# A change to a kernel

A Trainium2 kernel in raw Bass for eight cores. Each change is traced through the code before it is run; then its result is given, and at the end why.

## The inputs

From the reference program:

~~~python
kernel_name = 'mk_macaron_d1_jaxref_r8_2299a0'
~~~

The reference program's inputs, by name, type and shape, before any split over the cores:

~~~text
L0_attn_x: float32 [4, 1024, 128]
L0_attn_Wq: float32 [128, 128]
L0_attn_bq: float32 [128]
L0_attn_Wk: float32 [128, 128]
L0_attn_bk: float32 [128]
L0_attn_Wv: float32 [128, 128]
L0_attn_bv: float32 [128]
L0_attn_Wo: float32 [128, 128]
L0_attn_bo: float32 [128]
L0_ffn_Wg: float32 [128, 8]
L0_ffn_bg: float32 [8]
L0_ffn_W1: float32 [8, 128, 512]
L0_ffn_b1: float32 [8, 512]
L0_ffn_W2: float32 [8, 512, 128]
L0_ffn_b2: float32 [8, 128]
~~~

## The kernel

This version passes the check below. Parts that the changes do not touch are left out, as marked.

~~~python
from contextlib import ExitStack
import numpy as np
import concourse.bass as bass
import concourse.mybir as mybir
F32 = mybir.dt.float32
F32R = mybir.dt.float32r
U32 = mybir.dt.uint32
ALU = mybir.AluOpType
ACT = mybir.ActivationFunctionType
AX = mybir.AxisListType
P = 128
D = 128
B, S = 4, 1024
CORES = 8
CORES_PER_SEQ = CORES // B
OWN = S // CORES_PER_SEQ
TILES = S // P
EPS = 1e-5
E = 8
F = 512
HC = F // P
CH = 512
CT = CH // P
W_RING = 4
H_RING = 2
C_RING = 4
SPLIT_AHEAD = 3
GATE_AT = 1
BIASES = E * HC + E
BUSY_FFN = 5, 12
BUSY_LOGITS, BUSY_HIDDEN = 3, 2
BUSY = {("max", 0, 2): 5, ("turn_xn",): 6, ("max", 0, 4): 2, ("max", 0, 5): 4, ("place", 0): 6, ("turn_max",): 2}
BUSY |= {("max", 1, n): 1 for n in range(8)}
BUSY_DEN = 13
OWN_FIRST = 2
UNIT = 2
LAG = 2
H, DH = 16, 8
HG = 4
G = H // HG
SLOT = P // HG
ROWS = SLOT // DH
PARTS = ROWS - 1
SUM_ROW = 1
KT = S // P
QT = OWN // P
HALF = 512
PAIR = 2
RING = 7
QUERY, KEY, QUERY_SWAPPED, KEY_SWAPPED, VALUE = range(5)
MATS = 5
ATT_LOADS = 5 + G
SCALE = 1.0 / float(np.sqrt(DH))
C_ID, C_IOTA = 0, P
C_MB2 = P + CT * E
C_SLOT = C_MB2 + 1
C_END = C_SLOT + HG
def wait(eng, sem, n):
    if n > 0:
        eng.wait_ge(sem, n)
def three_pass(pe, out, lhs, rhs, start, stop, passes=range(3)):
    pairs = ((0, 0), (1, 0), (0, 1))
    for n in passes:
        a, b = pairs[n]
        ins = pe.matmul(out, lhs[a], rhs[b], start=start and n == 0, stop=stop and n == len(pairs) - 1)
    return ins
class Scope:
    def __init__(self, nc, ctx, tag):
        self.nc, self.ctx, self.tag = nc, ctx, tag
    def sb(self, name, shape, dt=F32):
        return self.ctx.enter_context(self.nc.sbuf_tensor(f"{self.tag}_{name}", shape, dt))
    def psum(self, name, shape):
        return self.ctx.enter_context(self.nc.psum_tensor(f"{self.tag}_{name}", shape, F32))
    def sem(self, name):
        return self.ctx.enter_context(self.nc.semaphore(f"{self.tag}_{name}"))
# ... lines 76 to 86 left out
        self.ones_row = k.sb("ones_row", [1, P])
# ... lines 88 to 90 left out
        self.xn_t = self.turned[:, 0:2, :]
# ... lines 92 to 95 left out
        self.xn_others = self.region[:, 3 * F:4 * F]
        self.att_w_raw = self.region[:, (W_RING // 2) * 2 * F:][:, 0:MATS * D].rearrange("p (m d) -> p m d", m=MATS)
        self.att_w = [k.sb(f"att_w_{p}", [P, MATS, D], F32R) for p in ("hi", "lo")]
        self.wo = k.sb("wo", [P, G, D])
        self.b_qk = k.sb("b_qk", [P, MATS])
        self.b_v = k.sb("b_v", [1, D])
# ... lines 102 to 130 left out
def part(h):
    return slice(h * OWN, (h + 1) * OWN)
def att_statistics(dve, kept, h):
    base = 2 * QT * h
    for t in range(QT):
        at = slice(h * OWN + t * P, h * OWN + (t + 1) * P)
        dve.bn_stats(kept.att_stats[:, t, :], kept.x_all[:, at]).then_inc(kept.ln_step, 1)
    dve.wait_ge(kept.ln_step, base + QT)
    for t in range(QT):
        dve.bn_aggr(kept.att_mean_var[:, t, :], kept.att_stats[:, t, :]).then_inc(kept.ln_step, 1)
    dve.wait_ge(kept.ln_step, base + 2 * QT)
    dve.tensor_scalar(kept.att_var_eps[:, :], kept.att_mean_var[:, :, 1], EPS, None, ALU.add).then_inc(kept.var_ready, 1)
def att_root(pool, kept, h):
    pool.wait_ge(kept.var_ready, h + 1)
    pool.tensor_tensor(kept.att_rstd[:, :], kept.att_var_eps[:, :], kept.half_power[:, :], ALU.pow).then_inc(kept.rstd_ready, 1)
def att_normalise(dve, kept, h):
    dve.wait_ge(kept.rstd_ready, h + 1)
    for t in range(QT):
        at = slice(h * OWN + t * P, h * OWN + (t + 1) * P)
        dve.tensor_scalar(kept.xn[:, t, :], kept.x_all[:, at], kept.att_mean_var[:, t, 0:1],
                          kept.att_rstd[:, t:t + 1], ALU.subtract, ALU.mult).then_inc(kept.xn_ready, 1)
def project(pe, kept, out, m, h):
    if h == 1:
        return pe.matmul(out, kept.att_w_raw[:, m, :], kept.xn_others, start=True, stop=True)
    return three_pass(pe, out, [w[:, m, :] for w in kept.att_w], [kept.xn_t[:, p, part(h)] for p in range(2)], True, True)
# ... lines 156 to 158 left out
    for table, (out, bank, w) in enumerate(((a, made, m), (b, swapped, m + 2))):
# ... lines 160 to 169 left out
def keep_busy(pe, out, left, right, n):
    for _ in range(n):
        pe.matmul(out, left, right, start=True, stop=True)
def slot_rows(kept, n):
    return kept.cst[:, C_SLOT:C_SLOT + HG].unsqueeze(2).to_broadcast([P, HG, n])
def fill_spread(pool, kept):
    pool.memset(kept.spread[:, :].bitcast(F32), 0.0).then_inc(kept.spread_filled, 1)
    pool.wait_ge(kept.spread_filled, 1)
    out = kept.spread[:, ROWS:].rearrange("p (j c) -> p j c", j=HG)[:, :, 0:SLOT:ROWS]
    pool.tensor_copy(out, kept.ident[:, 0:HG * DH].rearrange("p (j d) -> p j d", j=HG)).then_inc(kept.spread_filled, 1)
def spread(kept, j, r):
    return kept.spread[:, j * P + ROWS - r:(j + 1) * P + ROWS - r]
def place_queries(sp, kept, out, g, done):
    rows = slice(g * P // ROWS, (g + 1) * P // ROWS)
    for r, p in enumerate((kept.high, kept.high, kept.low)):
        sp.dma_start(out[r::ROWS, :].bitcast(F32), p[QUERY][rows, :].bitcast(F32)).then_inc(done, 16)
def place_keys(sp, kept, out, g, j, h, done, low_waited=None):
    rows = slice((g * HG + j) * DH, (g * HG + j + 1) * DH)
    for r, p in ((0, kept.high), (2, kept.high), (1, kept.low)):
        if p is kept.low and low_waited is not None:
            sp.wait_ge(*low_waited)
        sp.dma_start(out[j * SLOT + r:(j + 1) * SLOT:ROWS, j, :].bitcast(F32),
                     p[KEY][rows, part(h)].bitcast(F32)).then_inc(done, 16)
def ffn_phase(nc, tag, kept, n_tokens, ffn, first, c_dram, out_dram):
    NCH = n_tokens // CH
    LAST = NCH * E - 1
    x_all, ident, w_hi, w_lo, xn_t = kept.x_all, kept.ident, kept.w_hi, kept.w_lo, kept.xn_t
    iota = kept.cst[:, C_IOTA:C_IOTA + CT * E].rearrange("p (t e) -> p t e", e=E)
    with ExitStack() as ctx:
# ... lines 199 to 232 left out
        def own_pair(n):
            return h_ps[:, 2 * n:2 * n + 2, :]
# ... lines 235 to 271 left out
        LOADS = 4
        FILLED = 4 * first
# ... lines 274 to 278 left out
        def t_use(what, k):
            return t_uses.index((what, k))
        UNITS = HC // UNIT
        def unit(n):
            return slice(n * UNIT, (n + 1) * UNIT)
        def added(i):
            k, e = divmod(i, E)
            return k * (E - 1) + e
        def tokens(k):
            return slice(k * CH, (k + 1) * CH)
        def bodies(body):
            for k in range(NCH):
                body(k, first_chunk=k == 0, last=k == NCH - 1)
# ... lines 292 to 294 left out
            def store_rows(k):
                sp.wait_ge(t_drained, t_use("gate", k - 1) + 1)
                sp.dma_start(c_dram[k], c_rows[:, :]).then_inc(c_stored, 16)
                sp.wait_ge(c_stored, 16 * (k + 1))
            def widen(i):
                k, e = divmod(i, E)
                if i >= C_RING:
                    sp.wait_ge(y_scaled, i - C_RING + 1)
                sp.dma_start(c_wide[:, i % C_RING, :], c_dram[k][e, :].partition_broadcast(P)).then_inc(c_copied[i % C_RING], 16)
# ... lines 304 to 361 left out
            def root(k):
                pool.wait_ge(var_ready, k + 1)
                pool.tensor_tensor(rstd[:, :], var_eps[:, :], kept.half_power[:, :], ALU.pow).then_inc(rstd_ready, 1)
            def exponential(k):
                pool.wait_ge(shift_ready, 2 * (k + 1))
                pool.tensor_tensor(e_logit[:, :, :], kept.e_base[:, :, :], shifted[:, :, :], ALU.pow).then_inc(exp_ready, 1)
# ... lines 368 to 379 left out
            def step(ins):
                ins.then_inc(dve_step, 1)
                steps[0] += 1
            def settled():
                dve.wait_ge(dve_step, steps[0])
            def layernorm_stats(k):
                for t in range(CT):
                    step(dve.bn_stats(stats[:, t, :], x_all[:, k * CH + t * P:k * CH + (t + 1) * P]))
                settled()
                for t in range(CT):
                    step(dve.bn_aggr(mean_var[:, t, :], stats[:, t, :]))
                settled()
                dve.tensor_scalar(var_eps[:, :], mean_var[:, :, 1], EPS, None, ALU.add).then_inc(var_ready, 1)
            def layernorm_apply(k):
                dve.wait_ge(rstd_ready, k + 1)
                for t in range(CT):
                    dve.tensor_scalar(xn[:, t, :], x_all[:, k * CH + t * P:k * CH + (t + 1) * P], mean_var[:, t, 0:1],
                                      rstd[:, t:t + 1], ALU.subtract, ALU.mult).then_inc(xn_ready, 1)
            def transposed_low(k):
                dve.wait_ge(xhi_ready, k + 1)
                dve.tensor_tensor(xn_t[:, 1, tokens(k)], xn_whole[:, :], xn_t[:, 0, tokens(k)].bitcast(F32),
                                  ALU.subtract).then_inc(xlo_ready, 1)
            def wide(ap, n=E):
                return ap.unsqueeze(2).to_broadcast([P, CT, n])
            def gate_shift(k):
                dve.wait_ge(g_filled, k + 1)
                for t in range(CT):
                    step(dve.max(top[:, t, :], g_ps[:, t, :]))
                settled()
                dve.tensor_tensor(shifted[:, :, 0:E], g_ps[:, :, :], wide(top[:, :, 0]), ALU.subtract).then_inc(shift_ready, 1)
                dve.tensor_tensor(shifted[:, :, E], top[:, :, 1], top[:, :, 0], ALU.subtract).then_inc(shift_ready, 1)
            def gate_places(k):
                for t in range(CT):
                    step(dve.max_index(top_at[:, t, :], top[:, t, :], g_ps[:, t, :]))
                settled()
                dve.tensor_copy(top_atf[:, :, :], top_at[:, :, 0:2]).then_inc(logit_read, 1)
                dve.wait_ge(logit_read, k + 1)
                step(dve.tensor_tensor(hit[:, :, :, :], iota.unsqueeze(2).to_broadcast([P, CT, 2, E]),
                                       top_atf[:, :, :].unsqueeze(3).to_broadcast([P, CT, 2, E]), ALU.is_equal))
            def gate_weights(k):
                dve.wait_ge(exp_ready, k + 1)
                settled()
                step(dve.tensor_reduce(e_sum[:, :], e_logit[:, :, 0:E], AX.X, ALU.add))
                step(dve.tensor_scalar(e_two[:, :], e_logit[:, :, E], 1.0, None, ALU.add))
                step(dve.tensor_tensor(second_part[:, :, :], hit[:, :, 1, :], wide(e_logit[:, :, E]), ALU.mult))
                settled()
                step(dve.scalar_tensor_tensor(denominator[:, :], e_sum[:, :], 1e-8, e_two[:, :], ALU.mult, ALU.add))
                step(dve.tensor_tensor(numerator[:, :, :], hit[:, :, 0, :], second_part[:, :, :], ALU.add))
                settled()
                step(dve.reciprocal(reciprocal[:, :], denominator[:, :]))
                settled()
            def gate_combine(k):
                dve.tensor_tensor(comb[:, :, :], numerator[:, :, :], wide(reciprocal[:, :]), ALU.mult).then_inc(comb_ready, 1)
            def scale_result(i):
                k, e = divmod(i, E)
                dve.wait_ge(c_copied[i % C_RING], 16 * (i // C_RING + 1))
                dve.wait_ge(w2_done, i + 1)
                out = y_sum[:, k, :] if e == 0 else y_part[:, i % 2, :]
                dve.scalar_tensor_tensor(out, y_ps[:, i % 2, :], kept.b_col[:, E * HC + e:E * HC + e + 1],
                                         c_wide[:, i % C_RING, :], ALU.add, ALU.mult).then_inc(y_scaled, 1)
            def sum_result(i):
                k, e = divmod(i, E)
                if e == 0:
                    return
                dve.wait_ge(y_scaled, i + 1)
                wait(dve, y_added, added(i - 1))
                dve.tensor_tensor(y_sum[:, k, :], y_sum[:, k, :], y_part[:, i % 2, :], ALU.add).then_inc(y_added, 1)
            def hidden_low(i, n):
                dve.wait_ge(hi_ready, UNITS * i + (n + 1))
                wait(dve, w2_done, i - 1)
                c = unit(n)
                dve.tensor_tensor(h_lo[:, i % 2, c], h[:, i % H_RING, c], h_hi[:, i % 2, c].bitcast(F32),
                                  ALU.subtract).then_inc(lo_ready, 1)
            def add_result(k):
                n = t_use("y", k)
                dve.wait_ge(t_filled, n + 1)
                dve.tensor_tensor(x_all[:, tokens(k)], x_all[:, tokens(k)], t_ps[:, :], ALU.add).then_inc(t_drained, 1)
            def split(e):
                if e < SPLIT_AHEAD:
                    dve.wait_ge(w_high_act, e + 1)
                else:
                    dve.wait_ge(w_loaded[e % W_RING], 32 * (e // W_RING + 1))
                    dve.tensor_copy(w_hi[:, e, :], w_raw[:, e % W_RING, :]).then_inc(w_high, 1)
                    dve.wait_ge(w_high, e - SPLIT_AHEAD + 1)
                dve.tensor_tensor(w_lo[:, e, :], w_raw[:, e % W_RING, :], w_hi[:, e, :].bitcast(F32),
                                  ALU.subtract).then_inc(w_split, 1)
# ... lines 466 to 536 left out
            def own_maximum(n):
                dve.wait_ge(own_max_filled, n + 1)
                dve.tensor_reduce(kept.neg_max_part[:, 0, 2 * n:2 * n + 2, 0], own_pair(n), AX.X, ALU.max,
                                  negate=True).then_inc(own_max_read, 1)
# ... lines 541 to 553 left out
        def _(act):
            def transposed_high(k, n):
                act.wait_ge(t_filled, n + 1)
                wait(act, xlo_ready, k)
                wait(act, g_filled, k)
                act.activation(xn_whole[:, :], t_ps[:, :], ACT.Copy).then_inc(t_drained, 1)
                act.wait_ge(t_drained, n + 1)
                act.activation(xn_t[:, 0, tokens(k)], xn_whole[:, :], ACT.Copy).then_inc(xhi_ready, 1)
            def gate_out(k, n):
                act.wait_ge(t_filled, n + 1)
                wait(act, c_stored, 16 * k)
                act.activation(c_rows[:, :], t_ps[0:E, :], ACT.Copy, scale=0.5).then_inc(t_drained, 1)
            def gelu(k, e, n):
                i = k * E + e
                if i >= H_RING:
                    act.wait_ge(lo_ready, UNITS * (i - H_RING) + n + 1)
                for c in range(n * UNIT, (n + 1) * UNIT):
                    act.wait_ge(h_filled, first + HC * i + (c + 1))
                    act.activation(h[:, i % H_RING, c, :], h_ps[:, c, :], ACT.Gelu_apprx_tanh,
                                   bias=kept.b_col[:, e * HC + c:e * HC + c + 1]).then_inc(gelu_done, 1)
            def hidden_high(i, n):
                act.wait_ge(gelu_done, HC * i + (n + 1) * UNIT)
                wait(act, w2_done, i - 1)
                act.activation(h_hi[:, i % 2, unit(n)], h[:, i % H_RING, unit(n)], ACT.Copy).then_inc(hi_ready, 1)
            def weights_high(e):
                act.wait_ge(w_loaded[e % W_RING], 32)
                act.activation(w_hi[:, e, :], w_raw[:, e, :], ACT.Copy).then_inc(w_high_act, 1)
# ... lines 581 to 591 left out
            def body(k, first_chunk, last):
                for e in range(E):
# ... lines 594 to 596 left out
                    for n in range(UNITS):
# ... lines 598 to 600 left out
                        if first and last and (e, n) == (4, UNITS - 1):
                            act.wait_ge(t_filled, t_use("att_xn", NCH) + 1)
                            act.activation(xn_t[:, 0, part(0)], t_ps[:, :], ACT.Copy).then_inc(kept.xhi_ready, 1)
                        if i > 0:
                            hidden_high(i - 1, n)
# ... lines 606 to 613 left out
        def _(pe):
            def turn(n, ins_of):
                wait(pe, t_drained, n)
                for t in range(CT):
                    ins = ins_of(t)
                ins.then_inc(t_filled, 1)
            def turn_xn(k, n):
                def tile(t):
                    pe.wait_ge(xn_ready, CT * k + t + 1)
                    return pe.transpose(t_ps[:, t * P:(t + 1) * P], xn[:, t, :], ident)
                turn(n, tile)
            def logit_bias(k):
                wait(pe, logit_read, k)
                pe.matmul(g_ps[:, :, :], kept.ones_row[:, :], kept.bg_row[:, :].unsqueeze(1).to_broadcast([1, CT, E]),
                          start=True, stop=False)
            def logits(k, n):
                pe.wait_ge(t_drained, n + 1)
                for t in range(CT):
                    ins = pe.matmul(g_ps[:, t, :], xn_whole[:, t * P:(t + 1) * P], kept.wg[:, :], start=False, stop=t == CT - 1)
                ins.then_inc(g_filled, 1)
            def turn_gate(k, n):
                pe.wait_ge(comb_ready, k + 1)
                turn(n, lambda t: pe.transpose(t_ps[0:E, t * P:(t + 1) * P], comb[:, t, :], ident))
            def turn_result(k):
                pe.wait_ge(y_added, added(k * E + E - 1))
                turn(t_use("y", k), lambda t: pe.transpose(t_ps[:, t * P:(t + 1) * P], y_sum[:, k, t * P:(t + 1) * P], ident))
            def first_product(k, e):
                i = k * E + e
                def block(c, passes):
                    at = slice(c * P, (c + 1) * P)
                    return three_pass(pe, h_ps[:, c, :], [w_hi[:, e, at], w_lo[:, e, at]],
                                      [xn_t[:, p, tokens(k)] for p in range(2)], True, True, passes)
# ... lines 646 to 650 left out
                for c in range(HC):
                    if i > 0:
                        pe.wait_ge(gelu_done, HC * i + (c + 1 - HC))
                    block(c, range(2, 3) if c in ahead else range(3)).then_inc(h_filled, 1)
            def second_product(i):
                e = i % E
                wait(pe, y_scaled, i - 1)
                for c in range(HC):
                    if c % UNIT == 0:
                        pe.wait_ge(lo_ready, UNITS * i + c // UNIT + 1)
                    at = slice(F + c * P, F + (c + 1) * P)
                    ins = three_pass(pe, y_ps[:, i % 2, :], [w_hi[:, e, at], w_lo[:, e, at]],
                                     [h_hi[:, i % 2, c, :], h_lo[:, i % 2, c, :]], c == 0, c == HC - 1)
                ins.then_inc(w2_done, 1)
# ... lines 665 to 681 left out
            def body(k, first_chunk, last):
                for e in range(E):
# ... lines 684 to 698 left out
                    if first and last and e in (5, 6):
                        m, what = ((KEY, "att_key"), (QUERY, "att_query"))[e - 5]
                        pe.wait_ge(kept.att_w_split, 2)
                        pe.wait_ge(t_drained, t_use(what, NCH))
                        wait(pe, logit_read, NCH)
                        wait(pe, swapped_read, e - 5)
                        project(pe, kept, t_ps[:, :], m, 0).then_inc(t_filled, 1)
                        project(pe, kept, g_bank[:, :], m + 2, 0).then_inc(swapped_filled, 1)
                    if i >= LAG:
                        second_product(i - LAG)
# ... lines 709 to 713 left out
            def own_maximum(n):
                if n == 0:
                    pe.wait_ge(kept.query_placed[0], 16 * PARTS)
                    pe.wait_ge(gelu_done, HC * NCH * E)
                    pe.wait_ge(kept.own_placed[0], 16 * PARTS)
                for q in (2 * n, 2 * n + 1):
                    ins = pe.matmul(h_ps[:, q, :], kept.first_query[:, q * P:(q + 1) * P], kept.own_keys[:, 0, :],
                                    start=True, stop=True)
                ins.then_inc(own_max_filled, 1)
# ... lines 723 to 729 left out
def attention_phase(nc, tag, kept):
    x_all, ident = kept.x_all, kept.ident
    with ExitStack() as ctx:
        ph = Scope(nc, ctx, tag)
        BLOCKS = OWN // SLOT
        DEN_STEPS = 4
        SLOTS = (RING + 1) // 2
# ... lines 737 to 758 left out
        values_filled = ph.sem("values_filled")
        pro_filled = ph.sem("pro_filled")
# ... lines 761 to 775 left out
        out_done = ph.sem("out_done")
        UNITS = HG * QT * 2
        PAIRS = HG // PAIR
        POS = PAIRS * KT
        EXPS = PAIR * POS
        def unit(u):
            j, rest = divmod(u, 2 * QT)
            return j, rest // 2, rest % 2
        PAIRS_OF_MAX = HG * QT // 2
        start = [("max", 0, 2), ("max", 0, 3), ("turn_xn",), ("max", 0, 4), ("project",), ("max", 0, 5)]
        start += [("max", 0, 6), ("place", 0), ("place", 1), ("max", 0, 7), ("values",)]
        start += [("max", 1, n) for n in range(PAIRS_OF_MAX)] + [("turn_max",)]
        readers = {"project": 2, "place": 2, "values": 2}
        start_slot = {}
        for u in start:
            after_values = len(start_slot) > start.index(("values",))
            n = len(start_slot)
            start_slot[u] = (0, 1, 3)[(n - start.index(("values",)) - 1) % 3] if after_values else n % SLOTS
        def start_banks(u):
            return all_ps[:, 2 * start_slot[u]:2 * start_slot[u] + 2, :]
        def start_drained(u):
            return pro_drained[start_slot[u]]
        def start_count(u):
            return sum(readers.get(v[0], 1) for v in start[:start.index(u) + 1] if start_slot[v] == start_slot[u])
        def start_place(u):
            return [v for v in start if v != ("values",)].index(u) + 1
        def placed(t):
            return 16 * PARTS * (0, 1, 3, 5)[t]
        S_RING = RING // 2
        A_RING = RING - S_RING
        SUMS_AT = 1
        DEN_AT = range(2, 2 + DEN_STEPS)
        OUTPUT_AT, LAST_OUTPUT_AT = 9, POS - 1
        TURN_AT = POS - 2
        TURN, OUTPUT = UNITS, UNITS + 1
        a_uses = [[[] for p in range(POS)] for g in range(G)]
        coming = [(t, u) for t in range(1, G) for u in range(UNITS)]
        for g in range(G - 1):
            for p in range(POS):
                at_once = 3 - p % 2 if g == 0 and p < 12 else 2
                if g == G - 2 and not coming:
                    at_once = 0
                a_uses[g][p] = [coming.pop(0) for n in range(at_once)]
            a_uses[g][TURN_AT].append((g + 1, TURN))
            if g > 0:
                a_uses[g][OUTPUT_AT].append((g, OUTPUT))
        assert not coming
        EARLY = 2
        a_order = [use for g in range(G) for p in range(POS) for use in a_uses[g][p]]
        def place(t, u):
            return a_order.index((t, u))
        def a_bank(n):
            return ring_ps[:, n % A_RING, :]
        def s_bank(n):
            return ring_ps[:, A_RING + n % S_RING, :]
        WIDE = RING // PAIR
        def wide_bank(p):
            return ring_ps[:, p % WIDE * PAIR:(p % WIDE + 1) * PAIR, :]
        def out_tile(s, q):
            if s == G - 1:
                return ring_ps[:, q, 0:D]
            bank = a_bank(place(s + 1, OUTPUT)) if s < G - 2 else ring_ps[:, RING - 1, :]
            return bank[:, q * D:(q + 1) * D]
        def wait_output(eng, s):
            if s < G - 2:
                eng.wait_ge(a_filled, place(s + 1, OUTPUT) + 1)
            else:
                eng.wait_ge(out_done, s - (G - 2) + 1)
        block = ctx.enter_context(nc.Block())
        @block.sync
        def _(sp):
# ... lines 847 to 856 left out
            for g in range(G):
                t = g + 2
                for j in range(HG):
                    if t < G:
                        if t < len(keys):
                            sp.wait_ge(key_filled[t], 2 * HG)
                        else:
                            sp.wait_ge(s_filled, EXPS * (t - len(keys) + 1))
                        sp.wait_ge(key_placed[j], placed(t - 1))
                        for h in range(2):
# ... lines 867 to 871 left out
        def _(pool):
# ... lines 873 to 875 left out
            for h in range(2):
                at = slice(h * QT, (h + 1) * QT)
                pool.memset(value[:, at, :, :], 0.0).then_inc(value_filled, 1)
                pool.wait_ge(value_filled, 2 * h + 1)
                pool.memset(value[:, at, :, SUM_ROW:SUM_ROW + 1], 1.0).then_inc(value_filled, 1)
            pool.memset(max_cols[:, :, :], 0.0).then_inc(filled, 1)
            def fill(out):
                pool.memset(out.bitcast(F32), 0.0).then_inc(key_zeroed, 1)
            pool.wait_ge(kept.low_ready[KEY], 2)
            fill(keys[2][1])
            for u in (("project",), ("values",)):
                pool.wait_ge(start_drained(u), start_count(u))
            fill(keys[2][0])
            pool.wait_ge(key_zeroed, 2)
            for j in range(HG):
                for n in range(2):
                    pool.memset(keys[2][n][j * SLOT:(j + 1) * SLOT, j, :].bitcast(F32), 1.0).then_inc(key_filled[2], 1)
            pool.wait_ge(key_filled[2], 2 * HG)
            x = x_all[:, part(0)].rearrange("p (t d) -> p t d", d=D)
            pool.tensor_tensor(x, x, kept.b_o[:, :].unsqueeze(1).to_broadcast([P, QT, D]), ALU.add).then_inc(bo_added, 1)
            for s in range(G - 1):
                pool.wait_ge(den_step, DEN_STEPS * (s + 1))
                pool.tensor_tensor(head_sum[:, s % 2, :], head_sum[:, s % 2, :], den_back[:, :], ALU.mult).then_inc(head_scaled, 1)
        @block.vector
        def _(dve):
            def start_maximum(h, n):
                u = ("max", h, n)
                j, q = divmod(2 * n, QT)
                dve.wait_ge(pro_filled, start_place(u))
                dve.tensor_reduce(neg_max_part[:, h, q:q + 2, j], start_banks(u), AX.X, ALU.max,
                                  negate=True).then_inc(start_drained(u), 1)
            def maximum(t, u):
                n = place(t, u)
                if u == 0:
                    dve.wait_ge(max_ready, t)
                dve.wait_ge(a_filled, n + 1)
                j, q, h = unit(u)
                dve.tensor_reduce(neg_max_part[:, h, q, j:j + 1], a_bank(n), AX.X, ALU.max,
                                  negate=True).then_inc(a_drained, 1)
            cols = max_cols[:, :, :].rearrange("p q (j c) -> p q j c", c=SLOT)
            def max_columns(t):
                for out in (neg_max[:, :, :], cols[:, :, :, ROWS - 1].bitcast(F32R)):
                    dve.tensor_tensor(out, neg_max_part[:, 0], neg_max_part[:, 1], ALU.min).then_inc(max_joined, 1)
                dve.wait_ge(max_joined, 2 * (t + 1))
                dve.tensor_tensor(cols[:, :, :, 2 * ROWS - 1], neg_max[:, :, :], cols[:, :, :, ROWS - 1],
                                  ALU.subtract).then_inc(max_ready, 1)
            def queries_with_max(t, bank, drained):
                dve.tensor_tensor(query_max[:, t % 2, :], query[t % 2][:, :].bitcast(F32), bank, ALU.add).then_inc(drained, 1)
            def den(s, n):
# ... lines 925 to 932 left out
                elif n == 1:
                    ins = dve.reciprocal(den_r[:, :], block_sum[:, :, SUM_ROW])
                elif n == 2:
                    ins = dve.tensor_copy(blocks, den_r[:, :].unsqueeze(2).to_broadcast([P, BLOCKS, SLOT]))
                elif n == 3:
                    wait(dve, head_scaled, s)
                    ins = dve.transpose(den_back[:, :], blocks.rearrange("p b c -> p (b c)"))
                ins.then_inc(den_step, 1)
            att_statistics(dve, kept, 1)
            start_maximum(0, 2)
            att_normalise(dve, kept, 1)
            start_maximum(0, 3)
            start_maximum(0, 4)
            u = ("project",)
            rotate(dve, kept, KEY, 1, start_banks(u)[:, 0, :], start_banks(u)[:, 1, :],
                   [(pro_filled, start_place(u))] * 2, [(start_drained(u), start_count(u) - 1), (start_drained(u), start_count(u))])
            for n in range(5, PAIRS_OF_MAX):
                start_maximum(0, n)
            for n in range(PAIRS_OF_MAX):
                start_maximum(1, n)
            for n in range(PAIRS_OF_MAX - 3, PAIRS_OF_MAX):
                dve.wait_ge(start_drained(("max", 1, n)), start_count(("max", 1, n)))
            dve.wait_ge(filled, 1)
            max_columns(0)
            for n in range(EARLY):
                maximum(*a_uses[0][0][n])
            u = ("turn_max",)
            dve.wait_ge(pro_filled, start_place(u))
            queries_with_max(0, start_banks(u)[:, 0, :], start_drained(u))
            def add_output(bank, done):
                dve.wait_ge(bo_added, 1)
                dve.tensor_tensor(x_all[:, part(0)], x_all[:, part(0)], bank, ALU.add).then_inc(done, 1)
            for g in range(G):
                for p in range(POS):
                    for t, u in a_uses[g][p][EARLY if (g, p) == (0, 0) else 0:]:
                        n = place(t, u)
                        if u < UNITS:
                            maximum(t, u)
                        elif u == TURN:
                            dve.wait_ge(a_filled, n + 1)
                            queries_with_max(t, a_bank(n), a_drained)
                        else:
                            dve.wait_ge(a_filled, n + 1)
                            add_output(a_bank(n), a_drained)
                        if u == UNITS - 1:
                            dve.wait_ge(a_drained, place(t, u) + 1)
                            max_columns(t)
                    if p in DEN_AT and g > 0:
# ... lines 981 to 989 left out
            for at in tiles:
                dve.tensor_tensor(head_sum[:, s % 2, at], o_ps[:, at], den_back[:, at], ALU.mult).then_inc(head_scaled, 1)
            dve.wait_ge(out_added, 1)
            for q, at in enumerate(tiles):
                dve.wait_ge(out_done, q + 2)
                dve.tensor_tensor(x_all[:, at], x_all[:, at], out_tile(s, q), ALU.add).then_inc(out_added, 1)
        @block.scalar
        def _(act):
            act.activation(den_r[0:1, 0:1], kept.ones_row[0:1, 0:1], ACT.Exp).then_inc(exp_loaded, 1)
            u = ("turn_xn",)
            act.wait_ge(pro_filled, start_place(u))
            act.activation(kept.xn_others, start_banks(u)[:, 0, :], ACT.Copy).then_inc(start_drained(u), 1)
            for h in range(2):
                act.activation(keys[1][h], slot_rows(kept, OWN), ACT.Copy).then_inc(key_filled[1], 1)
            def take_keys(j):
                u = ("place", j // 2)
                act.wait_ge(pro_filled, start_place(u))
                act.wait_ge(kept.max_rows_filled, 1)
                act.activation(keys[0][1][:, j, :], start_banks(u)[:, j % 2, :], ACT.Identity,
                               bias=kept.max_rows[:, j:j + 1]).then_inc(start_drained(u), 1)
            def take_values(h):
                u = ("values",)
                act.wait_ge(values_filled, h + 1)
                act.wait_ge(value_filled, 2 * (h + 1))
                act.activation(value[:, h * QT:(h + 1) * QT, :, 0::ROWS],
                               start_banks(u)[:, h, :].rearrange("p (t h d) -> p t h d", t=QT, h=H), ACT.Copy).then_inc(start_drained(u), 1)
            for j in range(HG):
                take_keys(j)
            for h in range(2):
                take_values(h)
            def take_sums(s):
                act.wait_ge(o_done, KT * (s + 1))
                if s >= 2:
                    wait_output(act, s - 2)
                act.activation(head_sum[:, s % 2, :], o_ps[:, :], ACT.Copy).then_inc(sum_ready, 1)
            for g in range(G):
                for p in range(POS):
                    k, pair = divmod(p, PAIRS)
                    wait(act, o_done, g * KT + (k - 1))
                    if g < G - 1:
                        for n in range(PAIR):
                            act.wait_ge(s_filled, g * EXPS + (PAIR * p + n + 1))
                            act.activation(prob[:, k % 2, pair * PAIR + n, :], s_bank(g * EXPS + PAIR * p + n), ACT.Exp,
                                           scale=SCALE).then_inc(exp_done, 1)
                    else:
                        heads = slice(pair * PAIR, (pair + 1) * PAIR)
                        act.wait_ge(s_filled, g * EXPS + (PAIR * p + PAIR))
                        act.activation(prob[:, k % 2, heads, :], wide_bank(p), ACT.Exp,
                                       scale=SCALE).then_inc(exp_done, PAIR)
                    if p == SUMS_AT and g > 0:
                        take_sums(g - 1)
        @block.tensor
        def _(pe):
            def busy(out, n):
                keep_busy(pe, out, kept.w_hi[:, 0, 0:P], kept.w_hi[:, 0, 0:OWN], n)
            def make(u):
                first, second = start_banks(u)[:, 0, :], start_banks(u)[:, 1, :]
                wait(pe, start_drained(u), start_count(u) - readers.get(u[0], 1))
                busy(first, BUSY.get(u, 0))
                if u[0] == "turn_xn":
                    pe.wait_ge(kept.xn_ready, 2 * QT)
                    for t in range(QT):
                        ins = pe.transpose(first[:, t * P:(t + 1) * P], kept.xn[:, t, :], ident)
                elif u[0] == "project":
                    pe.wait_ge(start_drained(("turn_xn",)), start_count(("turn_xn",)))
                    project(pe, kept, first, KEY, 1)
                    ins = project(pe, kept, second, KEY_SWAPPED, 1)
                elif u[0] == "place":
                    heads = (2 * u[1], 2 * u[1] + 1)
                    pe.wait_ge(kept.spread_filled, 2)
                    pe.wait_ge(kept.high_ready[KEY], 2)
                    for j in heads:
                        for r in (0, 2):
                            pe.matmul((first, second)[j % 2], spread(kept, j, r), kept.high[KEY][:, part(1)], start=r == 0, stop=False)
                    pe.wait_ge(kept.low_ready[KEY], 2)
                    for j in heads:
                        ins = pe.matmul((first, second)[j % 2], spread(kept, j, 1), kept.low[KEY][:, part(1)], start=False, stop=True)
                elif u[0] == "max":
                    j, q = divmod(2 * u[2], QT)
                    if q == 0:
                        if u[1] == 0:
                            pe.wait_ge(own_placed[j], 16 * PARTS)
                        else:
                            placing = ("place", j // 2)
                            pe.wait_ge(start_drained(placing), start_count(placing) - 1 + j % 2)
                    for n, out in enumerate((first, second)):
                        ins = pe.matmul(out, query[0][:, (q + n) * P:(q + n + 1) * P], keys[0][u[1]][:, j, :], start=True, stop=True)
                elif u[0] == "turn_max":
                    pe.wait_ge(max_ready, 1)
                    for q in range(QT):
                        ins = pe.transpose(first[:, q * P:(q + 1) * P], max_cols[:, q, :], ident)
                ins.then_inc(pro_filled, 1)
            def value_tile(n):
                h, t = divmod(n, QT)
                u = ("values",)
                wait(pe, start_drained(u), start_count(u) - readers["values"])
                out = start_banks(("values",))[:, h, t * D:(t + 1) * D]
                at = slice(n * P, (n + 1) * P)
                if h == 1:
                    pe.matmul(out, kept.xn_others[:, t * P:(t + 1) * P], kept.att_w_raw[:, VALUE, :], start=True, stop=False)
                else:
                    three_pass(pe, out, [kept.xn_t[:, p, at] for p in range(2)], [w[:, VALUE, :] for w in kept.att_w], True, False)
                ins = pe.matmul(out, kept.ones_row[:, :], kept.b_v[:, :], start=False, stop=True)
                if t == QT - 1:
                    ins.then_inc(values_filled, 1)
            def maximum(t, u):
                n = place(t, u)
                j, q, h = unit(u)
                wait(pe, a_drained, n - A_RING + 1)
                if u == 0:
                    pe.wait_ge(query_placed[t % 2], 16 * PARTS * (t // 2 + 1))
                if (q, h) == (0, 0):
                    pe.wait_ge(key_placed[j], placed(t))
                pe.matmul(a_bank(n), query[t % 2][:, q * P:(q + 1) * P], keys[t % len(keys)][h][:, j, :],
                          start=True, stop=True).then_inc(a_filled, 1)
            def turn_max(t):
                n = place(t, TURN)
                wait(pe, a_drained, n - A_RING + 1)
                pe.wait_ge(max_ready, t + 1)
                for q in range(QT):
                    ins = pe.transpose(a_bank(n)[:, q * P:(q + 1) * P], max_cols[:, q, :], ident)
                ins.then_inc(a_filled, 1)
            def take(g, p, n):
                for t, u in a_uses[g][p][n:n + 1]:
                    if u < UNITS:
                        maximum(t, u)
                    elif u == TURN:
                        turn_max(t)
                    else:
                        output(t - 1)
            def score(g, p, n):
                k, pair = divmod(p, PAIRS)
                i = PAIR * p + n
                if i == 0:
                    if g == 0:
                        pe.wait_ge(start_drained(("values",)), start_count(("values",)))
                        pe.wait_ge(start_drained(("turn_max",)), start_count(("turn_max",)))
                    else:
                        pe.wait_ge(a_drained, place(g, TURN) + 1)
                if g < G - 1:
                    wait(pe, exp_done, g * EXPS + i - S_RING + 1)
                    out = s_bank(g * EXPS + i)
                else:
                    if n == 0:
                        pe.wait_ge(exp_done, g * EXPS + PAIR * max(p - WIDE + 1, 0))
                    out = wide_bank(p)[:, n, :]
                pe.matmul(out, keys[g % len(keys)][k // QT][:, pair * PAIR + n, k % QT * P:(k % QT + 1) * P], query_max[:, g % 2, :],
                          start=True, stop=True).then_inc(s_filled, 1)
            def sums(g, k):
                pe.wait_ge(exp_done, g * EXPS + HG * (k + 1))
                if k == 0:
                    wait(pe, sum_ready, g)
                for j in range(HG):
                    ins = pe.matmul(o_ps[j * SLOT:(j + 1) * SLOT, :], value[:, k, g * HG + j, :], prob[:, k % 2, j, :],
                                    start=k == 0, stop=k == KT - 1)
                ins.then_inc(o_done, 1)
            def output(s):
                if s < G - 2:
                    pe.wait_ge(a_drained, place(s + 1, OUTPUT) - A_RING + 1)
                for q in range(QT):
                    pe.wait_ge(head_scaled, s + 1 + (q if s == G - 1 else 0))
                    ins = pe.matmul(out_tile(s, q), head_sum[:, s % 2, q * P:(q + 1) * P], kept.wo[:, s, :],
                                    start=True, stop=True)
                    if s == G - 1 or q == QT - 1:
                        ins.then_inc(out_done if s >= G - 2 else a_filled, 1)
            for u in start[:-1]:
                if u != ("values",):
                    make(u)
                if u[0:2] == ("max", 1):
                    value_tile(u[2])
            for n in range(EARLY):
                u = ("max", 1, PAIRS_OF_MAX - 2)
                pe.wait_ge(start_drained(u), start_count(u))
                take(0, 0, n)
            make(start[-1])
            for g in range(G):
                for p in range(POS):
                    k, pair = divmod(p, PAIRS)
                    for n in range(PAIR):
                        score(g, p, n)
                        if (g, p) != (0, 0) or n >= EARLY:
                            take(g, p, n)
                    for n in range(PAIR, len(a_uses[g][p])):
                        take(g, p, n)
                    if p == 0 and g > 0:
                        sums(g - 1, KT - 1)
                    if k >= 1 and pair == PAIRS - 1:
                        sums(g, k - 1)
                    if (g, p) == (G - 1, LAST_OUTPUT_AT):
                        output(g - 1)
            sums(G - 1, KT - 1)
            busy(ring_ps[:, RING - 2, :], BUSY_DEN)
            output(G - 1)
def program(nc, a, out):
    with ExitStack() as ctx:
        kept = Kept(nc, ctx)
        c_dram = [nc.dram_tensor(f"combine_weights{n}", (E, CH), F32, kind="Internal").ap() for n in range(3)]
        ffn_phase(nc, "ffn1", kept, S, a, True, c_dram[0:2], None)
        attention_phase(nc, "attn", kept)
        ffn_phase(nc, "ffn2", kept, OWN, a, False, c_dram[2:], out)
def constants():
    c = np.zeros((P, C_END), np.float32)
    c[:, C_ID:C_ID + P] = np.eye(P)
    c[:, C_IOTA:C_IOTA + CT * E] = np.tile(np.arange(E), CT)
    c[:, C_MB2] = np.arange(P) // E == 1
    c[:, C_SLOT:C_SLOT + HG] = np.arange(P)[:, None] // SLOT == np.arange(HG)
    return c
def token_order(core):
    return np.roll(np.arange(S), -OWN * (core % CORES_PER_SEQ))
def rotary_table(order):
    freq = 1.0 / 10000.0 ** (np.arange(0, DH, 2) / DH)
    freqs = np.concatenate((freq, freq))[::2]
    angle = order[None, :] * np.repeat(freqs, 2)[:, None]
    sign = np.where(np.arange(DH) % 2, 1, -1)[:, None]
    table = np.stack((np.cos(angle), sign * np.sin(angle)), axis=1)
    return np.tile(table, (H, 1, 1)).reshape(P, 2 * S).astype(np.float32)
def shared_arrays(inputs):
    a = {n: np.ascontiguousarray(inputs["L0_ffn_" + n]) for n in ("Wg", "bg", "W1", "b1", "W2", "b2")}
    swapped = np.arange(D) ^ 1
    q, k, v = (inputs["L0_attn_W" + n] for n in "qkv")
    a["W"] = np.stack((q, k, q[:, swapped], k[:, swapped], v))
    q, k, v = (inputs["L0_attn_b" + n] for n in "qkv")
    a["b_qk"] = np.stack((q, k, q[swapped], k[swapped], v), axis=1)
    a["b_v"] = np.ascontiguousarray(inputs["L0_attn_bv"])
    a["b_o"] = np.ascontiguousarray(inputs["L0_attn_bo"])
    a["Wo"] = np.ascontiguousarray(inputs["L0_attn_Wo"])
    a["constants"] = constants()
    return a
def core_arrays(x, core):
    order = token_order(core)
    return {"x": np.ascontiguousarray(x[core // CORES_PER_SEQ][order]), "rope": rotary_table(order)}
def kernel(**inputs):
# ... lines 1222 to 1227 left out
    args = {n: nc.dram_tensor(f"in_{n}", v.shape, mybir.dt.from_np(v.dtype), kind="ExternalInput").ap()
            for n, v in arrays[0].items()}
    out = nc.dram_tensor("out_0", (OWN, D), F32, kind="ExternalOutput").ap()
# ... lines 1231 to 1234 left out
~~~

## The check

Each version is built for the chip and then run in the instruction-level simulator with its race detector on. The run must end, and the outputs must be finite and agree with the reference within bounds. A version can fail by a data race, a semaphore race, a deadlock, NaN or inf, wrong values, a read of memory that it has not written, or a refusal by the build. The simulator fills memory that was never written with NaN and refuses most reads of bytes that still belong to an earlier tile.

## Change 1, to the kernel above

~~~diff
--- before.py
+++ after.py
@@ -29,10 +29,10 @@
 BIASES = E * HC + E
 BUSY_FFN = 5, 12
 BUSY_LOGITS, BUSY_HIDDEN = 3, 2
-BUSY = {("max", 0, 2): 5, ("turn_xn",): 6, ("max", 0, 4): 2, ("max", 0, 5): 4, ("place", 0): 6, ("turn_max",): 2}
-BUSY |= {("max", 1, n): 1 for n in range(8)}
+BUSY = {("turn_xn",): 6, ("max", 0, 3): 2, ("max", 0, 4): 3, ("max", 0, 5): 3, ("place", 0): 4}
+BUSY |= {("max", 1, n): 1 if n < 5 else 2 for n in range(8)}
 BUSY_DEN = 13
-OWN_FIRST = 2
+OWN_FIRST = 1
 UNIT = 2
 LAG = 2
 H, DH = 16, 8
@@ -782,23 +782,22 @@
             j, rest = divmod(u, 2 * QT)
             return j, rest // 2, rest % 2
         PAIRS_OF_MAX = HG * QT // 2
-        start = [("max", 0, 2), ("max", 0, 3), ("turn_xn",), ("max", 0, 4), ("project",), ("max", 0, 5)]
-        start += [("max", 0, 6), ("place", 0), ("place", 1), ("max", 0, 7), ("values",)]
+        start = [("max", 0, 1), ("turn_xn",), ("max", 0, 2), ("max", 0, 3), ("project",), ("max", 0, 4), ("max", 0, 5)]
+        start += [("place", 0), ("max", 0, 6), ("place", 1), ("max", 0, 7)]
         start += [("max", 1, n) for n in range(PAIRS_OF_MAX)] + [("turn_max",)]
         readers = {"project": 2, "place": 2, "values": 2}
-        start_slot = {}
-        for u in start:
-            after_values = len(start_slot) > start.index(("values",))
-            n = len(start_slot)
-            start_slot[u] = (0, 1, 3)[(n - start.index(("values",)) - 1) % 3] if after_values else n % SLOTS
+        start_slot = {u: (1, 3, 0)[n % 3] for n, u in enumerate(start)}
+        start_slot[("values",)] = 2
         def start_banks(u):
             return all_ps[:, 2 * start_slot[u]:2 * start_slot[u] + 2, :]
         def start_drained(u):
             return pro_drained[start_slot[u]]
         def start_count(u):
+            if u == ("values",):
+                return readers["values"]
             return sum(readers.get(v[0], 1) for v in start[:start.index(u) + 1] if start_slot[v] == start_slot[u])
         def start_place(u):
-            return [v for v in start if v != ("values",)].index(u) + 1
+            return start.index(u) + 1
         def placed(t):
             return 16 * PARTS * (0, 1, 3, 5)[t]
         S_RING = RING // 2
@@ -820,8 +819,10 @@
             if g > 0:
                 a_uses[g][OUTPUT_AT].append((g, OUTPUT))
         assert not coming
-        EARLY = 2
+        EARLY, EARLY_READ = 4, 2
         a_order = [use for g in range(G) for p in range(POS) for use in a_uses[g][p]]
+        early = a_order[:EARLY]
+        later_uses = [[[use for use in uses if use not in early] for uses in group] for group in a_uses]
         def place(t, u):
             return a_order.index((t, u))
         def a_bank(n):
@@ -883,8 +884,7 @@
                 pool.memset(out.bitcast(F32), 0.0).then_inc(key_zeroed, 1)
             pool.wait_ge(kept.low_ready[KEY], 2)
             fill(keys[2][1])
-            for u in (("project",), ("values",)):
-                pool.wait_ge(start_drained(u), start_count(u))
+            pool.wait_ge(values_filled, 1)
             fill(keys[2][0])
             pool.wait_ge(key_zeroed, 2)
             for j in range(HG):
@@ -939,8 +939,9 @@
                     ins = dve.transpose(den_back[:, :], blocks.rearrange("p b c -> p (b c)"))
                 ins.then_inc(den_step, 1)
             att_statistics(dve, kept, 1)
+            start_maximum(0, 1)
+            att_normalise(dve, kept, 1)
             start_maximum(0, 2)
-            att_normalise(dve, kept, 1)
             start_maximum(0, 3)
             start_maximum(0, 4)
             u = ("project",)
@@ -954,17 +955,19 @@
                 dve.wait_ge(start_drained(("max", 1, n)), start_count(("max", 1, n)))
             dve.wait_ge(filled, 1)
             max_columns(0)
-            for n in range(EARLY):
-                maximum(*a_uses[0][0][n])
-            u = ("turn_max",)
-            dve.wait_ge(pro_filled, start_place(u))
-            queries_with_max(0, start_banks(u)[:, 0, :], start_drained(u))
+            for t, u in early[:EARLY_READ]:
+                maximum(t, u)
+            turn = ("turn_max",)
+            dve.wait_ge(pro_filled, start_place(turn))
+            queries_with_max(0, start_banks(turn)[:, 0, :], start_drained(turn))
+            for t, u in early[EARLY_READ:]:
+                maximum(t, u)
             def add_output(bank, done):
                 dve.wait_ge(bo_added, 1)
                 dve.tensor_tensor(x_all[:, part(0)], x_all[:, part(0)], bank, ALU.add).then_inc(done, 1)
             for g in range(G):
                 for p in range(POS):
-                    for t, u in a_uses[g][p][EARLY if (g, p) == (0, 0) else 0:]:
+                    for t, u in later_uses[g][p]:
                         n = place(t, u)
                         if u < UNITS:
                             maximum(t, u)
@@ -1013,10 +1016,10 @@
                 act.wait_ge(value_filled, 2 * (h + 1))
                 act.activation(value[:, h * QT:(h + 1) * QT, :, 0::ROWS],
                                start_banks(u)[:, h, :].rearrange("p (t h d) -> p t h d", t=QT, h=H), ACT.Copy).then_inc(start_drained(u), 1)
+            take_values(0)
             for j in range(HG):
                 take_keys(j)
-            for h in range(2):
-                take_values(h)
+            take_values(1)
             def take_sums(s):
                 act.wait_ge(o_done, KT * (s + 1))
                 if s >= 2:
@@ -1079,17 +1082,18 @@
                     for q in range(QT):
                         ins = pe.transpose(first[:, q * P:(q + 1) * P], max_cols[:, q, :], ident)
                 ins.then_inc(pro_filled, 1)
+            def value_bias(h):
+                pe.matmul(start_banks(("values",))[:, h, :], kept.ones_row[:, :], kept.b_v[:, :].unsqueeze(1).to_broadcast([1, QT, D]),
+                          start=True, stop=False)
             def value_tile(n):
                 h, t = divmod(n, QT)
                 u = ("values",)
-                wait(pe, start_drained(u), start_count(u) - readers["values"])
                 out = start_banks(("values",))[:, h, t * D:(t + 1) * D]
                 at = slice(n * P, (n + 1) * P)
                 if h == 1:
-                    pe.matmul(out, kept.xn_others[:, t * P:(t + 1) * P], kept.att_w_raw[:, VALUE, :], start=True, stop=False)
+                    ins = pe.matmul(out, kept.xn_others[:, t * P:(t + 1) * P], kept.att_w_raw[:, VALUE, :], start=False, stop=t == QT - 1)
                 else:
-                    three_pass(pe, out, [kept.xn_t[:, p, at] for p in range(2)], [w[:, VALUE, :] for w in kept.att_w], True, False)
-                ins = pe.matmul(out, kept.ones_row[:, :], kept.b_v[:, :], start=False, stop=True)
+                    ins = three_pass(pe, out, [kept.xn_t[:, p, at] for p in range(2)], [w[:, VALUE, :] for w in kept.att_w], False, t == QT - 1)
                 if t == QT - 1:
                     ins.then_inc(values_filled, 1)
             def maximum(t, u):
@@ -1109,14 +1113,14 @@
                 for q in range(QT):
                     ins = pe.transpose(a_bank(n)[:, q * P:(q + 1) * P], max_cols[:, q, :], ident)
                 ins.then_inc(a_filled, 1)
-            def take(g, p, n):
-                for t, u in a_uses[g][p][n:n + 1]:
-                    if u < UNITS:
-                        maximum(t, u)
-                    elif u == TURN:
-                        turn_max(t)
-                    else:
-                        output(t - 1)
+            def take(use):
+                t, u = use
+                if u < UNITS:
+                    maximum(t, u)
+                elif u == TURN:
+                    turn_max(t)
+                else:
+                    output(t - 1)
             def score(g, p, n):
                 k, pair = divmod(p, PAIRS)
                 i = PAIR * p + n
@@ -1153,24 +1157,28 @@
                     if s == G - 1 or q == QT - 1:
                         ins.then_inc(out_done if s >= G - 2 else a_filled, 1)
             for u in start[:-1]:
-                if u != ("values",):
-                    make(u)
-                if u[0:2] == ("max", 1):
-                    value_tile(u[2])
-            for n in range(EARLY):
-                u = ("max", 1, PAIRS_OF_MAX - 2)
+                make(u)
+                if u == ("max", 0, 1):
+                    for h in range(2):
+                        value_bias(h)
+                    for n in range(QT):
+                        value_tile(n)
+                if u[0:2] == ("max", 1) and u[2] < QT:
+                    value_tile(QT + u[2])
+            for n, use in enumerate(early):
+                u = ("max", 1, PAIRS_OF_MAX - 2 + n // 2)
                 pe.wait_ge(start_drained(u), start_count(u))
-                take(0, 0, n)
+                take(use)
             make(start[-1])
             for g in range(G):
                 for p in range(POS):
                     k, pair = divmod(p, PAIRS)
                     for n in range(PAIR):
                         score(g, p, n)
-                        if (g, p) != (0, 0) or n >= EARLY:
-                            take(g, p, n)
-                    for n in range(PAIR, len(a_uses[g][p])):
-                        take(g, p, n)
+                        for use in later_uses[g][p][n:n + 1]:
+                            take(use)
+                    for use in later_uses[g][p][PAIR:]:
+                        take(use)
                     if p == 0 and g > 0:
                         sums(g - 1, KT - 1)
                     if k >= 1 and pair == PAIRS - 1:
~~~

### Trace

1. The diff, hunk by hunk.
 - `BUSY` and `OWN_FIRST`: the filler matmul counts change, and the pairs of head 0 done in the first FFN go from 2 to 1.
 - `start`: new order beginning at `("max", 0, 1)`. `("values",)` leaves the list and owns slot 2, and the other units rotate over slots 1, 3, 0. `start_count` and `start_place` follow.
 - `EARLY` 4, `EARLY_READ` 2, `early`, `later_uses`: A-ring uses.
 - Pool: one wait, `values_filled >= 1`, replaces two waits before `fill(keys[2][0])`.
 - DVE: `start_maximum(0, 1)` is added, and two early maxima move behind the turn read.
 - ACT: `take_values(0)` moves before `take_keys`.
 - PE: `value_bias`, bias-first accumulation, `take(use)`, new issue loops.

2. `OWN_FIRST = 1`. The loops that use it are left out. `own_maximum(0)` writes `neg_max_part[:, 0, 0:2, 0]`. The added unit has `divmod(2, 4) = (0, 2)`, so it writes `neg_max_part[:, 0, 2:4, 0]`; no column is lost. Its PE branch skips the `own_placed` wait because q is 2. Is head 0 placed by then? PE already executed `pe.wait_ge(kept.own_placed[0], 16 * PARTS)` and the query wait in `own_maximum(0)`, earlier on the same queue.

3. Slots, by index:
 - Slot 1 (banks 2,3): max01, max03, max05, place1, max11, max14, max17.
 - Slot 3 (banks 6,7): turn_xn, project, place0, max07, max12, max15, turn_max.
 - Slot 0 (banks 0,1): max02, max04, max06, max10, max13, max16.
 - Slot 2 (banks 4,5): values.

 Counts on slot 3 are 1, 3, 5, 6, 7, 8, 9. On slot 1 they are 1, 2, 3, 5, 6, 7, 8, and on slot 0 they are 1 to 6. `make` waits for `start_count(u) - readers`, which is every earlier drain of the slot: 3 for place0, 5 for max07, 5 for max11, 8 for turn_max. A slot whose semaphore takes both ACT and DVE increments therefore has them in order, since each next fill follows the previous drains. Slot 2 receives only the two ACT increments.

4. Can the start queue lock? PE issues max01, the values of half 0, then turn_xn, which needs `xn_ready` 8. DVE reaches `att_normalise` after max01, already filled. ACT copies turn_xn; project waits for that. DVE drains 01, 02, 03, 04 and only then calls `rotate` (partly left out). PE reaches max04 needing max02 drained, and max05 needing max03. place0 waits for rotate's drains, and max06 needs max04. place1 needs max05, which DVE reads after rotate. max07 needs both place0 readers on ACT.

 ACT is first held at `take_values(0)`, which needs `values_filled` 1 (issued by PE before turn_xn) and `value_filled` 2, which Pool reaches ahead of its `low_ready` wait in the printed lines. `take_keys(2)` then waits for place 10. PE needs `take_values(1)` only at `score`. The chain advances.

5. `pro_filled`: each `make` adds one in list order, so `start.index(u) + 1` is exact, with project 5, place0 8, place1 10, max07 11 and turn_max 20. `start_place(("values",))` has no printed caller.

6. Keys for `("max", 1, n)`: max10 wants slot 3 at 4, max12 wants 5; `make(max07)` already waited for 5. max14 wants slot 1 at 4 and max16 wants 5; max11 waited for 5. So ACT's writes to `keys[0][1]` are complete before those reads.

7. Value banks. `value_bias(h)` writes all 512 columns of bank 4 or 5 with `start=True`. The Trainium skill's PSUM page states that `first_mm` clears the whole 2 KiB bank's bits over the written quadrants and sets those of the written columns; later matmuls without it add. Every later tile has `start=False`, so each tile is bias plus product. Would another unit clear bank 4 or 5 while bank 5 waits for tiles 4 to 7? Slots 0, 1 and 3 never map there.

 The operand is `[1, QT, D]` by zero step, K = 1, 512 columns, one bank. The output is written as `[P, 512]` rather than three-dimensional, unlike `logit_bias`; element counts agree and nothing printed objects to the rank. The late `stop` at `t == QT - 1` has the form of `logits`.

8. Inputs of the moved tiles. Tiles 0 to 3 read `xn_t` part 0 and `att_w`. PE consumed exactly those planes with `att_w_split` waited for in the FFN `project` calls. `b_v` is read earlier than before; the line that waits for its load is left out, and none of the PE waits it formerly followed within attention names that load. Tiles 4 to 7 read `xn_others`; `project` had PE wait for turn_xn's drain, and they come later.

9. Pool's weaker wait. `keys[2][0]` is defined in left-out lines. Is the dropped project wait missed? Pool first waits for `low_ready[KEY]` at 2, produced by rotating the project banks, so project on PE has ended. Then `values_filled >= 1` means tiles 0 to 3 have ended; the increment sits on the last matmul, and the Trainium skill's TensorE page says matmuls complete in program order. Readers of `xn_t` are therefore finished.

 Half-1 tiles read `xn_others` and `att_w_raw` later. A buffer overlaid on those would be exposed. A key half is 4 × 512 fp32 = 8 KiB, exactly the two `xn_t` planes of 1024, which fits the wait chosen; the alias itself cannot be confirmed.

10. Early maxima. `a_uses[0][0]` holds three uses and `[0][1]` two, so `early` is units 0 to 3 of t=1 and `later_uses[0][0]` is empty. A-banks are 0, 1, 2, 3. PE waits for max16 (banks 0,1) for n = 0, 1 and max17 (banks 2,3) for n = 2, 3: matching. All four have j = 0, so the single `key_placed[0]` wait at u = 0 covers them. The next use, u = 4, is place 4 on bank 0 and waits `a_drained >= 1`.

 DVE's overwrite of `neg_max_part` follows `max_ready >= 1`, after both reads. DVE then reads 0 and 1, bank 6, then 2 and 3; PE issued all four before turn_max, and PE's turn_max needs only max15 drained and `max_ready` 1. No cycle there.

11. Hand-over to the scores: s-banks are 4, 5, 6. `score(0,0,0)` waits for values at 2 and turn_max at 9. Banks 4 and 5 are drained by ACT and bank 6 by DVE. Bank 7 was last used by max15, which was drained before turn_max. ACT reading bank 4 in `take_values(0)` overlaps only PE writes to other banks.

12. Remaining traces: PE, DVE and `place` all follow `a_order`. Filler matmuls come after the slot wait, and the real product overwrites them.

13. Weighing: every printed slot, count, bank and order agrees. The riskiest new access is Pool's earlier zeroing of `keys[2][0]`, closed for `xn_t` by `pool.wait_ge(values_filled, 1)` with its alias unseen. The rank of the bias output is a smaller doubt. The forecast is a pass; a race on that buffer would be the likeliest failure.

Verdict before the run: it passes the check (chance of passing: 80 in 100).

### Result

The version passed the check.

## Why change 1 passed

A near version failed with a data race:

~~~text
PsumBankConflict: PSUM bank conflict (core 0): PE WRITE(attn_all_ps) and the earlier DVE READ(attn_all_ps) both use PSUM bank 0, partitions 0-31, and nothing orders them: the earlier instruction is DVE instruction #205 and engine PE is only synchronized with DVE instructions through #204.
Prior Instruction I-1596 : DVE TensorReduce wait:S[attn_pro_filled]>=19 out=[dt.float32@kept_neg_max_part_set+27:[[32, 128], [4, 2]]] in=[dt.float32@attn_all_ps_set:[[4096, 128], [512, 2], [1, 512]]] op=AluOpType.max axis=AxisListType.X negate=True  update:S[attn_pro_drained0]++1
[cut]
~~~

From that version to this one:

~~~diff
--- before.py
+++ after.py
@@ -787,5 +787,5 @@
         start += [("max", 1, n) for n in range(PAIRS_OF_MAX)] + [("turn_max",)]
         readers = {"project": 2, "place": 2, "values": 2}
-        start_slot = {u: (0, 1, 3)[n % 3] for n, u in enumerate(start)}
+        start_slot = {u: (1, 3, 0)[n % 3] for n, u in enumerate(start)}
         start_slot[("values",)] = 2
         def start_banks(u):
~~~

The placement of the last maxima is where it could most easily break. Before `take(use)`, PE waits on `("max", 1, PAIRS_OF_MAX - 2 + n // 2)`: unit ("max", 1, 6) for early uses 0 and 1, unit ("max", 1, 7) for uses 2 and 3. Those uses write A-banks 0, 1, 2, 3. With `(1, 3, 0)[n % 3]`, indices 17 and 18 of `start` give slots 0 and 1, so the units waited for are exactly the last readers of banks 0,1 and 2,3.

The near version's `(0, 1, 3)[n % 3]` puts index 17 in slot 3 and index 18 in slot 0. The message's DVE reduce waits `attn_pro_filled` for 19, updates `attn_pro_drained0`, and writes offset 27 = 16 + 2·4 + 3, which is h 1, q 2, j 3: unit ("max", 1, 7), reading banks 0 and 1. PE was synchronized only through #204, likely unit ("max", 1, 6). The PE writer is likely early use 0 in bank 0, issued after the wait on that earlier unit.

The deciding rule comes from the message and is also on the PSUM page of the Trainium skill: PE and DVE may not touch one bank and quadrant at once.

On a chip. No chip run of this version is shown, and a pass in the simulator leaves that open.

The trace in hindsight. Step 10 decided it: "PE waits for max16 (banks 0,1) for n = 0, 1 and max17 (banks 2,3) for n = 2, 3: matching." Recounted, this holds, as do the slot lists and counts of step 3. Two claims are false. Step 1 says that "two early maxima move behind the turn read"; DVE read uses 2 and 3 after the turn before the change as well, and it is PE that now issues them ahead of the turn. Step 4: "ACT is first held at `take_values(0)`"; ACT waits earlier, at `act.wait_ge(pro_filled, start_place(u))` for turn_xn, place 2. The conclusion there is unaffected, since turn_xn, the first unit on slot 3, has no earlier drain to wait for and waits only on `xn_ready`.

Steps 8 and 9 rested on left-out lines: the load of `b_v` and the storage behind `keys[2][0]`, whose alias with `xn_t` was a guess. The pass settles, for the checker, the earlier `b_v` read, the rank doubt of step 7 and Pool's weaker wait. It does not show the alias.

To carry over. When a change reassigns PSUM slots and lets another ring write those banks early, compute the last reader of each bank under the new mapping and check that the writer's wait covers that unit and not only an earlier one.
